# A change to a kernel

A Trainium2 kernel in Tile. Each change is traced through the code before it is run; then its result is given, and at the end why.

## The inputs

From the reference program:

~~~python
kernel_name = 'mk_seq_preln_d1_jaxref_r8_923712'
_drawn_inputs = setup_inputs
def setup_inputs(seed: int=0):
    np.random.seed(seed)
    _w = jnp.asarray
    def _L0_attn_setup():
        import jax, jax.numpy as jnp
        import numpy as np
        D_MODEL = 128
        D_STATE = 16
        D_CONV = 4
        EXPAND = 2
        D_INNER = EXPAND * D_MODEL
        DT_RANK = (D_MODEL + 15) // 16
        BATCH = 2
        SEQLEN = 256
        key = jax.random.key(seed)
        ks = jax.random.split(key, 8)
        s = lambda k, shape, scale: jax.random.normal(k, shape, dtype=jnp.float32) * scale
        return {'x': s(ks[0], (BATCH, SEQLEN, D_MODEL), 1.0), 'W_in': s(ks[1], (D_MODEL, 2 * D_INNER), D_MODEL ** (-0.5)), 'conv_w': s(ks[2], (D_INNER, 1, D_CONV), 0.3), 'conv_b': jnp.zeros((D_INNER,), dtype=jnp.float32), 'W_x': s(ks[3], (D_INNER, DT_RANK + 2 * D_STATE), D_INNER ** (-0.5)), 'W_dt': s(ks[4], (DT_RANK, D_INNER), 2.0 * DT_RANK ** (-0.5)), 'b_dt': s(ks[5], (D_INNER,), 0.1), 'A_log': jnp.log(jnp.tile(jnp.arange(1, D_STATE + 1, dtype=jnp.float32), (D_INNER, 1))), 'D': jnp.ones((D_INNER,), dtype=jnp.float32), 'W_out': s(ks[6], (D_INNER, D_MODEL), D_INNER ** (-0.5))}
    _L0_attn_in = _L0_attn_setup()
    def _L0_ffn_setup():
        import jax, jax.numpy as jnp
        import numpy as np
        B, T, C = (4, 256, 128)
        E, FF, TOPK = (8, 256, 2)
        key = jax.random.key(seed)
        k1, k2, k3, k4 = jax.random.split(key, 4)
        s_in = 1.0 / np.sqrt(C)
        s_ff = 1.0 / np.sqrt(FF)
        return {'x': jax.random.normal(k1, (B, T, C), dtype=jnp.float32), 'gate_w': jax.random.normal(k2, (E, C), dtype=jnp.float32) * s_in, 'w1': jax.random.normal(k3, (E, FF, C), dtype=jnp.float32) * s_in, 'w2': jax.random.normal(k4, (E, C, FF), dtype=jnp.float32) * s_ff}
    _L0_ffn_in = _L0_ffn_setup()
    _d = {'L0_attn_x': _L0_attn_in['x'], 'L0_attn_W_in': _L0_attn_in['W_in'], 'L0_attn_conv_w': _L0_attn_in['conv_w'], 'L0_attn_conv_b': _L0_attn_in['conv_b'], 'L0_attn_W_x': _L0_attn_in['W_x'], 'L0_attn_W_dt': _L0_attn_in['W_dt'], 'L0_attn_b_dt': _L0_attn_in['b_dt'], 'L0_attn_A_log': _L0_attn_in['A_log'], 'L0_attn_D': _L0_attn_in['D'], 'L0_attn_W_out': _L0_attn_in['W_out'], 'L0_ffn_gate_w': _L0_ffn_in['gate_w'], 'L0_ffn_w1': _L0_ffn_in['w1'], 'L0_ffn_w2': _L0_ffn_in['w2']}
    _x0 = _d['L0_attn_x']
    _d['L0_attn_x'] = jax.random.normal(jax.random.fold_in(jax.random.key(seed), 1), (32, 256, 128), dtype=_x0.dtype)
    del _x0
    return _d
def setup_inputs(seed=0):
    import zlib
    import numpy as np
    out = dict(_drawn_inputs(seed))
    spreads = {'L0_attn_conv_b': (0.0, 0.1), 'L0_attn_D': (1.0, 0.2)}
    factors = {'L0_attn_b_dt': 3.332}
    for name, (base, spread) in spreads.items():
        noise = np.random.default_rng([zlib.crc32(name.encode()), seed]).standard_normal(out[name].shape)
        drawn = base * np.exp(spread * noise) if base else spread * noise
        out[name] = jnp.asarray(drawn.astype(out[name].dtype))
    for name, factor in factors.items():
        out[name] = (out[name] * factor).astype(out[name].dtype)
    return out
~~~

## The kernel

This version passes the check below. Lines that stand in the diff are not repeated here, as marked.

~~~python
from contextlib import ExitStack
import concourse.bass as bass
import concourse.tile as tile
from concourse import mybir
from concourse.masks import make_identity
from concourse._compat import with_exitstack
F32 = mybir.dt.float32
F32R = mybir.dt.float32r
AF = mybir.ActivationFunctionType
ALU = mybir.AluOpType
AX = mybir.AxisListType
P = 128
BPT = 2
L = 256
TOK = BPT * L
Q = TOK // P
DI = 256
DC = DI // P
NS = 16
NP = NS // 2
RK = 8
KC = 4
PADL = 4
E = 8
FF = 256
# ... lines 26 to 48 stand in the diff
    tc: tile.TileContext,
    x: bass.AP,
    w_in: bass.AP,
    conv_w: bass.AP,
    conv_b: bass.AP,
    w_x: bass.AP,
    w_dt: bass.AP,
    b_dt: bass.AP,
    a_log: bass.AP,
    d_skip: bass.AP,
    w_out: bass.AP,
# ... lines 60 to 65 stand in the diff
    NT = x.shape[0] // TOK
    PSUM = bass.MemoryType.PSUM
    DRAM = bass.MemoryType.DRAM
    cp = ctx.enter_context(tc.tile_pool(name="const", bufs=1))
    pw = ctx.enter_context(tc.tile_pool(name="pw", bufs=2))
    ps_y = ctx.enter_context(tc.tile_pool(name="ps_y", bufs=1, space=PSUM))
    ps_u = ctx.enter_context(tc.tile_pool(name="ps_u", bufs=1, space=PSUM))
    ps_d = ctx.enter_context(tc.tile_pool(name="ps_d", bufs=1, space=PSUM))
    ps_w = ctx.enter_context(tc.tile_pool(name="ps_w", bufs=4, space=PSUM))
    dram = ctx.enter_context(tc.tile_pool(name="dram", bufs=2, space=DRAM))
    xq = x.rearrange("(n q p) d -> n p q d", q=Q, p=P)
    oq = out.rearrange("(n q p) d -> n p q d", q=Q, p=P)
# ... lines 78 to 100 stand in the diff
    def psw(name):
# ... lines 102 to 133 stand in the diff
            nc.gpsimd.memset(t.bitcast(F32)[:, :, :PADL], 0.0)
        for t in da_bufs:
            nc.gpsimd.memset(t[:, :, :, 0:1], 0.0)
        nc.vector.tensor_mul(
            cwb, cwb, w_in_sb[:, :DI].unsqueeze(1).to_broadcast([P, KC, DI])
# ... lines 139 to 150 stand in the diff
        nc.sync.dma_start(out=gt, in_=gate_t)
        split(gt_r, gt)
        for hf in range(2):
            w1h = big(f"w1h{hf}").rearrange("p c (e f) -> p (c e) f", f=FF)
            es = slice(hf * E // 2, (hf + 1) * E // 2)
# ... lines 156 to 171 stand in the diff
        mv = d["mv"] = pw.tile([P, Q, 2], F32, tag="mv", name=f"mv_{what}{i}")
        for q in range(Q):
# ... lines 174 to 214 stand in the diff
        k = 0
        for a, b in PARTS:
            for j in range(KC):
                nc.tensor.matmul(
                    pcv,
                    wc_r[a][:, j, c * P : (c + 1) * P],
                    xt1_r[b][:, :, o + j : o + j + L],
                    start=(k == 0),
# ... lines 223 to 234 stand in the diff
                    pd[s * HR : (s + 1) * HR, :L],
                    wx_sb[:, c, :],
                    d["u", c][:, s * L : (s + 1) * L],
                    start=(c == 0),
# ... lines 239 to 256 stand in the diff
                    pg[:, hf, :],
                    xt1_r[a][:, s, PADL + hf * P : PADL + (hf + 1) * P],
                    wr_r[b],
# ... lines 260 to 297 stand in the diff
            n = 2 * p + m
            nc.scalar.activation(
                da_of(i, k)[:, m, :, 1:], de[:, :, 1:], AF.Exp, scale=a_sb[:, c, n : n + 1]
            )
    rows = {}
    def load_rows(i, k, what):
        _, p = pair(k)
        nb, o = (NB, 0) if what == "b" else (NC_, NS)
        back = nb if what == "b" else nb - 1
        if NP <= k < NP + back:
            rows[what, i, k] = rows[what, i, STEPS - 1 - k]
            return
        r = pw.tile([P, 2, TOK], F32, tag=f"r{what}", name=f"r{what}_{i}_{k}", bufs=nb)
        o += 2 * p
        nc.sync.dma_start(
# ... lines 313 to 319 stand in the diff
        d = st[i]
        db = d["db"] = ps_d.tile([P, 2, TOK], F32, tag="db", name=f"db_{i}_{k}")
        nc.vector.tensor_mul(
            db, d["du"].unsqueeze(1).to_broadcast([P, 2, TOK]), rows["b", i, k]
        )
    def scan(i, k):
        d = st[i]
        h = d["h", k] = pw.tile([P, 2, TOK], F32, tag="h", name=f"h_{i}_{k}", bufs=NH)
        nc.vector.tensor_tensor_scan(
            flat(h),
            da_of(i, k).rearrange("p a b c -> p (a b c)"),
            flat(d["db"]),
            0.0,
# ... lines 333 to 377 stand in the diff
            for c in range(DC):
                nc.tensor.matmul(
                    po[:, q, :],
                    d["yt", c][:, q * P : (q + 1) * P],
                    wo_sb[:, c, :],
# ... lines 383 to 407 stand in the diff
                    psc[:, q, :],
                    d["xt"][a][:, q * P : (q + 1) * P],
                    gt_r[b],
# ... lines 411 to 445 stand in the diff
        sm = pw.tile([P, Q], F32, tag="sm", name=f"sm_{i}")
# ... lines 447 to 466 stand in the diff
        pe = d["pe", e] = psw(f"pe_{i}_{e}").rearrange("p (q d) -> p q d", q=Q)
        for q in range(Q):
            for f in range(FC):
                nc.tensor.matmul(
                    pe[:, q, :],
                    hs[:, f, q * P : (q + 1) * P],
                    w2_sb[:, e, f, :],
# ... lines 474 to 552 stand in the diff
    L0_attn_conv_w,
    L0_attn_conv_b,
    L0_attn_W_x,
    L0_attn_W_dt,
    L0_attn_b_dt,
    L0_attn_A_log,
    L0_attn_D,
    L0_attn_W_out,
    L0_ffn_gate_w,
    L0_ffn_w1,
    L0_ffn_w2,
):
    import numpy as np
    import concourse.bacc as bacc
    from concourse.bass_utils import run_bass_kernel_spmd
# ... lines 568 to 573 stand in the diff
        "conv_w": np.asarray(L0_attn_conv_w).reshape(DI, KC).T,
        "conv_b": per_channel(L0_attn_conv_b),
        "w_x": np.asarray(L0_attn_W_x),
        "w_dt": np.asarray(L0_attn_W_dt),
        "b_dt": np.asarray(L0_attn_b_dt).reshape(1, DI),
        "a_log": per_channel(L0_attn_A_log),
        "d_skip": per_channel(L0_attn_D),
        "w_out": np.asarray(L0_attn_W_out),
# ... lines 582 to 587 stand in the diff
    args = [
        nc.dram_tensor(k, v.shape, mybir.dt.from_np(v.dtype), kind="ExternalInput").ap()
        for k, v in arrays.items()
    ]
    o = nc.dram_tensor("out", arrays["in_x"].shape, F32, kind="ExternalOutput").ap()
    with tile.TileContext(nc) as tc:
        mamba_moe_kernel(tc, *args, o)
    r = run_bass_kernel_spmd(nc, [arrays], core_ids=[0])
    return r.results[0]["out"].reshape(np.shape(L0_attn_x))
~~~

## The check

Each version is built for the chip and then run in the instruction-level simulator with its race detector on. The run must end, and the outputs must be finite and agree with the reference within bounds. A version can fail by a data race, a semaphore race, a deadlock, NaN or inf, wrong values, a read of memory that it has not written, or a refusal by the build. The simulator fills memory that was never written with NaN and refuses most reads of bytes that still belong to an earlier tile. Tile gives a tile its slot at its first write; tiles of one tag take their slots in the order in which the code first writes them, while other ready work may be reordered; a deadlock over slots is found when the kernel is built.

## Change 1, to the kernel above

~~~diff
--- before.py
+++ after.py
@@ -26,23 +26,48 @@
 FC = FF // P
 EPS = 1e-5
 STEPS = DC * NP
+TINY = 1.1754943508222875e-38
+HR = 64
 DT0 = 2 * NS
-ONE = DT0 + RK
-HR = 64
+ONE = DT0 + 3 * RK
 EXP_SET = "natural_log_exp_and_others"
 NDA = 9
 NB = 4
 NC_ = 4
 NH = 3
 NHS = 8
-ON_ACT = (0, 1, 2, 7)
-T_YSUM, T_INPUT, T_SCAN = 0.0, 0.1, 0.55
-DECAYS_AT = {
-    0: -2.0, 1: -1.8, 2: -1.0, 3: -0.8, 4: 0.0, 5: 0.2, 6: 1.0, 7: 1.2, 8: 2.3,
-    9: 3.0, 10: 3.2, 11: 4.6, 12: 4.8, 13: 12.0, 14: 13.0, 15: 13.2,
+ON_ACT = (0, 1, 2, 6, 7)
+TIMES = {
+    "ldx": -26.0, "st1": -23.3, "rs1": -22.6, "mr1": -21.7, "ap1": -21.6, "tr1": -15.6,
+    "hi1": -15.5, "lo1": -14.9, "cv0": -13.6, "cv1": -12.6, "u0": -11.2, "u1": -11.1,
+    "wx": -11.0, "sb": -10.5, "bcd": -10.4, "rh": -9.6, "rl": -9.3, "gp0": -8.6, "gp1": -8.4,
+    "gs0": -8.3, "gs1": -8.0, "zz": -7.0, "ab0": -6.7, "ab1": -6.6, "ex": -5.2, "ep": -5.0,
+    "kk": -4.5, "ln": -4.3, "lk": -4.2, "de0": -3.2, "de1": -3.0,
+    "dk0": -2.0, "dk1": -1.8, "dk2": -1.0, "dk3": -0.8, "dk4": 0.0, "dk5": 0.2, "dk6": 1.0,
+    "dk7": 1.2, "dk8": 2.3, "dk9": 3.0, "dk10": 3.2, "dk11": 4.0, "dk12": 4.7, "dk13": 12.0,
+    "dk14": 13.0, "dk15": 13.2,
+    "du0": 0.05, "du1": 8.05, "ud0": 0.6, "ud1": 8.6, "yz0": 9.2, "yz1": 17.2, "yt0": 9.8,
+    "yt1": 17.7, "ye0": 10.0, "ye1": 17.9,
+    "ldr": 14.0, "op": 18.4, "x2": 19.2, "st2": 19.4, "rs2": 19.7, "mr2": 20.2, "ap2": 20.1,
+    "tr2": 20.9, "hi2": 21.0, "lo2": 21.5, "gt": 22.0, "sc": 22.4, "r0": 22.6, "r1": 23.4,
+    "r2": 23.8, "r3": 24.4, "r4": 24.6, "rx": 27.0, "rw": 27.6, "sto": 35.0,
 }
-IN_AT = (21.5, 22.5, 23.5, 24.3, 24.7, 25.3, 25.7, 26.5)
-OUT_AT = (26.7, 27.6, 28.6, 29.6, 30.6, 31.6, 32.6, 33.6)
+IN_AT = (21.6, 22.5, 23.5, 24.3, 24.7, 25.3, 25.7, 26.1)
+OUT_AT = (26.9, 27.9, 28.6, 29.6, 30.6, 31.6, 32.6, 33.6)
+for _e in range(E):
+    for _f in range(FC):
+        TIMES[f"wi{_e}{_f}"] = IN_AT[_e] + 0.1 * _f
+        TIMES[f"si{_e}{_f}"] = IN_AT[_e] + 0.2 + 0.1 * _f
+    TIMES[f"wo{_e}"] = OUT_AT[_e]
+    TIMES[f"as{_e}"] = TIMES[f"ad{_e}"] = max(OUT_AT[_e] + 0.6, 27.7)
+    TIMES[f"aa{_e}"] = max(OUT_AT[_e] + 0.9, 28.0)
+for _k in range(STEPS):
+    TIMES[f"in{_k}"] = _k + 0.1
+    TIMES[f"sc{_k}"] = _k + 0.55
+    TIMES[f"cm{_k}"] = _k + 0.6
+    TIMES[f"ys{_k}"] = _k + 2.0
+    TIMES[f"rb{_k}"] = max(_k - NB, -4) + 0.6 if _k < NP else _k - NB + 0.6
+    TIMES[f"rc{_k}"] = max(_k - NC_, -4) + 1.6 if _k < NP else _k - NC_ + 1.6
 @with_exitstack
 def mamba_moe_kernel(
     ctx: ExitStack,
@@ -60,6 +85,7 @@
     gate_t: bass.AP,
     w1_t: bass.AP,
     w2_t: bass.AP,
+    marks: bass.AP,
     out: bass.AP,
 ):
     nc = tc.nc
@@ -78,23 +104,23 @@
     ident = cp.tile([P, P], F32, name="ident")
     cb_sb = cp.tile([P, DC], F32, name="cb_sb")
     wx_sb = cp.tile([P, DC, HR], F32, name="wx_sb")
-    one_sb = cp.tile([P, 1], F32, name="one_sb")
-    wdt_sb = cp.tile([P, DI], F32, name="wdt_sb")
+    marks_sb = cp.tile([P, 3], F32, name="marks_sb")
     a_sb = cp.tile([P, DC, NS], F32, name="a_sb")
-    dd_sb = cp.tile([P, DC, P], F32, name="dd_sb")
+    dsk_sb = cp.tile([P, DC], F32, name="dsk_sb")
     mhalf = cp.tile([P, Q], F32, name="mhalf")
-    before = cp.tile([P, E, E], F32, name="before")
+    thr = cp.tile([P, E, E], F32, name="thr")
     wo_sb = cp.tile([P, DC, P], F32, name="wo_sb")
     w2_sb = cp.tile([P, E, FC, P], F32, name="w2_sb")
     wc_r = [cp.tile([P, KC, DI], F32R, name=f"wc_r{k}") for k in range(2)]
     wr_r = [cp.tile([P, DI], F32R, name=f"wr_r{k}") for k in range(2)]
     w1_r = [cp.tile([P, E, FF], F32R, name=f"w1_r{k}") for k in range(2)]
     gt_r = [cp.tile([P, E], F32R, name=f"gt_r{k}") for k in range(2)]
+    wdt_r = cp.tile([P, BPT, DI], F32R, name="wdt_r")
     xt1_r = [cp.tile([P, BPT, PADL + L], F32R, name=f"xt1_r{k}") for k in range(2)]
     da_bufs = [cp.tile([P, 2, BPT, L], F32, name=f"da_{k}") for k in range(NDA)]
     PARTS = ((0, 1), (1, 0), (0, 0))
-    def split(parts, src, eng=None):
-        (eng or nc.vector).tensor_copy(parts[0], src)
+    def split(parts, src):
+        nc.vector.tensor_copy(parts[0], src)
         nc.vector.tensor_tensor(parts[1], src, parts[0].bitcast(F32), ALU.subtract)
     def flat(t):
         return t.rearrange("p a b -> p (a b)")
@@ -102,32 +128,37 @@
         return ps_w.tile([P, TOK], F32, tag="w", name=name)
     def big(name):
         return pw.tile([P, DC, TOK], F32, tag="hs", name=name, bufs=NHS)
-    st = {}
-    todo = []
-    def at(time, piece):
-        todo.append((time, len(todo), piece))
+    st = {i: {} for i in range(NT)}
     def load_x(i, what):
-        t = pw.tile([P, Q, P], F32, tag="x", name=f"x{what}_{i}", bufs=2)
+        t = st[i]["x"] = pw.tile([P, Q, P], F32, tag="x", name=f"x{what}_{i}", bufs=2)
         nc.sync.dma_start(out=t, in_=xq[i])
-        return t
     def setup_first():
-        st[0] = {"x": load_x(0, "a")}
+        load_x(0, "a")
         w_in_sb = big("w_in")[:, 0, :]
         nc.sync.dma_start(out=w_in_sb, in_=w_in)
         cwb = big("cwb").rearrange("p c (k d) -> p (c k) d", d=DI)
         nc.scalar.dma_start(out=cwb, in_=conv_w.unsqueeze(0).to_broadcast([P, KC, DI]))
         nc.scalar.dma_start(out=cb_sb, in_=conv_b)
+        nc.scalar.dma_start(out=marks_sb, in_=marks)
         nc.gpsimd.memset(wx_sb, 0.0)
         wx_v = w_x.rearrange("(c p) n -> p c n", p=P)
         nc.sync.dma_start(out=wx_sb[:, :, :DT0], in_=wx_v[:, :, RK:])
-        nc.sync.dma_start(out=wx_sb[:, :, DT0 : DT0 + RK], in_=wx_v[:, :, :RK])
-        for r in (DT0, HR + DT0):
-            nc.sync.dma_start(out=wdt_sb[r : r + RK, :], in_=w_dt)
-            nc.sync.dma_start(out=wdt_sb[r + RK : r + RK + 1, :], in_=b_dt)
+        for r in range(3):
+            nc.sync.dma_start(
+                out=wx_sb[:, :, DT0 + r * RK : DT0 + (r + 1) * RK], in_=wx_v[:, :, :RK]
+            )
+        wdt = big("wdt").rearrange("p c (s d) -> p (c s) d", d=DI)[:, :BPT, :]
+        nc.gpsimd.memset(wdt, 0.0)
+        for s in range(BPT):
+            for r in range(3):
+                o = s * HR + DT0 + r * RK
+                nc.sync.dma_start(out=wdt[o : o + RK, s, :], in_=w_dt)
+            for r in range(2):
+                o = s * HR + ONE + r
+                nc.sync.dma_start(out=wdt[o : o + 1, s, :], in_=b_dt)
         al = pw.tile([P, DC, NS], F32, tag="sm0", name="al", bufs=1)
         nc.scalar.dma_start(out=al, in_=a_log)
-        dsk = pw.tile([P, DC], F32, tag="sm1", name="dsk", bufs=1)
-        nc.scalar.dma_start(out=dsk, in_=d_skip)
+        nc.scalar.dma_start(out=dsk_sb, in_=d_skip)
         nc.gpsimd.memset(mhalf, -0.5)
         make_identity(nc, ident)
         for t in xt1_r:
@@ -139,12 +170,13 @@
         )
         split(wc_r, cwb)
         split(wr_r, w_in_sb[:, DI:])
-        nc.vector.tensor_add(one_sb, ident[:, ONE : ONE + 1], ident[:, HR + ONE : HR + ONE + 1])
-        nc.scalar.preload_act_table_set(EXP_SET)
+        wdt_h = big("wdt_h").rearrange("p c (s d) -> p (c s) d", d=DI)[:, :BPT, :].bitcast(F32R)
+        nc.vector.tensor_copy(wdt_h, wdt)
+        nc.vector.scalar_tensor_tensor(
+            wdt_r, wdt_h.bitcast(F32), marks_sb[:, 2:3], wdt, ALU.mult, ALU.add
+        )
         nc.scalar.activation(a_sb, al, AF.Exp)
         nc.vector.tensor_scalar_mul(a_sb, a_sb, -1.0)
-        for c in range(DC):
-            nc.vector.tensor_scalar_mul(dd_sb[:, c, :], ident, dsk[:, c : c + 1])
     def setup_rest():
         nc.sync.dma_start(out=wo_sb, in_=w_out.rearrange("(c p) m -> p c m", p=P))
         gt = pw.tile([P, E], F32, tag="sm0", name="gt", bufs=1)
@@ -156,16 +188,27 @@
             nc.sync.dma_start(out=w1h, in_=w1_t[:, es, :])
             split([t[:, es, :] for t in w1_r], w1h)
         nc.sync.dma_start(out=w2_sb, in_=w2_t)
-        nc.gpsimd.memset(before, 1.0)
+        nc.gpsimd.memset(thr, -TINY)
         nc.gpsimd.affine_select(
-            out=before,
-            in_=before,
+            out=thr,
+            in_=thr,
             compare_op=ALU.is_gt,
             fill=0.0,
             base=0,
             pattern=[[1, E], [-1, E]],
             channel_multiplier=0,
         )
+    pieces = {}
+    def piece(name, *args):
+        def add(fn):
+            pieces[name] = lambda i: fn(i, *args)
+            return fn
+        return add
+    table = [None]
+    def need(which):
+        if which == "exp" and table[0] != "exp":
+            nc.scalar.preload_act_table_set(EXP_SET)
+        table[0] = which
     def ln_stats(i, src, what):
         d = st[i]
         sta = pw.tile([P, Q, 6], F32, tag="st", name=f"st_{what}{i}")
@@ -174,41 +217,62 @@
             nc.vector.bn_stats(sta[:, q, :], src[:, q, :])
         for q in range(Q):
             nc.vector.bn_aggr(mv[:, q, :], sta[:, q, :])
-        ve = pw.tile([P, Q], F32, tag="ve", name=f"ve_{what}{i}")
+        ve = d["ve"] = pw.tile([P, Q], F32, tag="ve", name=f"ve_{what}{i}")
         nc.vector.tensor_scalar_add(ve, mv[:, :, 1], EPS)
-        rs = d["rs"] = pw.tile([P, Q], F32, tag="rs", name=f"rs_{what}{i}")
-        nc.gpsimd.tensor_tensor(rs, ve, mhalf, ALU.pow)
+    def ln_rs(i, what):
+        rs = st[i]["rs"] = pw.tile([P, Q], F32, tag="rs", name=f"rs_{what}{i}")
+        nc.gpsimd.tensor_tensor(rs, st[i]["ve"], mhalf, ALU.pow)
+    def ln_mr(i, what):
+        d = st[i]
+        mr = d["mr"] = pw.tile([P, Q], F32, tag="mr", name=f"mr_{what}{i}")
+        nc.vector.scalar_tensor_tensor(mr, d["mv"][:, :, 0], -1.0, d["rs"], ALU.mult, ALU.mult)
     def ln_apply(i, src, what):
         d = st[i]
-        mr = pw.tile([P, Q], F32, tag="mr", name=f"mr_{what}{i}")
-        nc.vector.scalar_tensor_tensor(mr, d["mv"][:, :, 0], -1.0, d["rs"], ALU.mult, ALU.mult)
         xn = d["xn"] = pw.tile([P, Q, P], F32, tag="xn", name=f"xn_{what}{i}", bufs=1)
         for q in range(Q):
             nc.scalar.activation(
                 xn[:, q, :],
                 src[:, q, :],
                 AF.Identity,
-                bias=mr[:, q : q + 1],
+                bias=d["mr"][:, q : q + 1],
                 scale=d["rs"][:, q : q + 1],
             )
     def transposes(dst, src):
         for q in range(Q):
             nc.tensor.transpose(dst[:, q * P : (q + 1) * P], src[:, q, :], ident)
-    def load_in(i):
-        st[i] = {"x": load_x(i, "a")}
-    def norm1(i):
+    @piece("ldx")
+    def _(i):
+        if i > 0:
+            load_x(i, "a")
+    @piece("st1")
+    def _(i):
         ln_stats(i, st[i]["x"], "a")
-    def norm1_apply(i):
+    @piece("rs1")
+    def _(i):
+        ln_rs(i, "a")
+    @piece("mr1")
+    def _(i):
+        ln_mr(i, "a")
+    @piece("ap1")
+    def _(i):
         ln_apply(i, st[i]["x"], "a")
-    def norm1_t(i):
-        pt = psw(f"pt_a{i}")
+    @piece("tr1")
+    def _(i):
+        pt = st[i]["pt"] = psw(f"pt_a{i}")
         transposes(pt, st[i]["xn"])
-        v = pt.rearrange("p (s t) -> p s t", s=BPT)
+    @piece("hi1")
+    def _(i):
+        v = st[i]["pt"].rearrange("p (s t) -> p s t", s=BPT)
         nc.scalar.copy(xt1_r[0][:, :, PADL:], v)
+    @piece("lo1")
+    def _(i):
+        v = st[i]["pt"].rearrange("p (s t) -> p s t", s=BPT)
         nc.vector.tensor_tensor(
             xt1_r[1][:, :, PADL:], v, xt1_r[0].bitcast(F32)[:, :, PADL:], ALU.subtract
         )
-    def conv(i, c):
+    @piece("cv0", 0)
+    @piece("cv1", 1)
+    def _(i, c):
         pc = st[i]["pc", c] = psw(f"pc_{i}_{c}")
         pcv = pc.rearrange("p (s t) -> p s t", s=BPT)
         o = PADL - KC + 1
@@ -223,12 +287,16 @@
                     stop=(k == 3 * KC - 1),
                 )
                 k += 1
-    def silu_u(i, c):
+    @piece("u0", 0)
+    @piece("u1", 1)
+    def _(i, c):
+        need("silu")
         u = st[i]["u", c] = pw.tile([P, TOK], F32, tag="u", name=f"u_{i}_{c}", bufs=3)
-        nc.scalar.activation(u, st[i].pop(("pc", c)), AF.Silu, bias=cb_sb[:, c : c + 1])
-    def project(i):
-        d = st[i]
-        pd = psw(f"pd_{i}")
+        nc.scalar.activation(u, st[i]["pc", c], AF.Silu, bias=cb_sb[:, c : c + 1])
+    @piece("wx")
+    def _(i):
+        d = st[i]
+        pd = d["pd"] = psw(f"pd_{i}")
         for c in range(DC):
             for s in range(BPT):
                 nc.tensor.matmul(
@@ -239,18 +307,32 @@
                     stop=(c == DC - 1),
                     skip_group_check=True,
                 )
-        s_sb = d["s"] = pw.tile([P, L], F32, tag="s", name=f"s_{i}", bufs=1)
-        nc.scalar.activation(s_sb, pd[:, :L], AF.Identity, bias=one_sb)
-        bc = d["bc"] = dram.tile([DT0, TOK], F32, tag="bc", name=f"bc_{i}")
+    @piece("sb")
+    def _(i):
+        s_sb = st[i]["s"] = pw.tile([P, L], F32, tag="s", name=f"s_{i}", bufs=1)
+        nc.scalar.activation(s_sb, st[i]["pd"][:, :L], AF.Identity, bias=marks_sb[:, 0:1])
+    @piece("bcd")
+    def _(i):
+        bc = st[i]["bc"] = dram.tile([DT0, TOK], F32, tag="bc", name=f"bc_{i}")
         for s in range(BPT):
             nc.sync.dma_start(
-                out=bc[:, s * L : (s + 1) * L], in_=s_sb[s * HR : s * HR + DT0, :]
+                out=bc[:, s * L : (s + 1) * L], in_=st[i]["s"][s * HR : s * HR + DT0, :]
             )
-    def gates(i, s):
-        d = st[i]
-        if s == 0:
-            d["g"] = pw.tile([P, Q, DI], F32, tag="g", name=f"g_{i}")
-        pg = psw(f"pg_{i}_{s}").rearrange("p (h d) -> p h d", h=L // P)
+    @piece("rh")
+    def _(i):
+        rh = st[i]["rh"] = pw.tile([P, L], F32R, tag="rh", name=f"rh_{i}", bufs=1)
+        nc.scalar.copy(rh, st[i]["s"])
+    @piece("rl")
+    def _(i):
+        d = st[i]
+        r = d["r"] = pw.tile([P, L], F32R, tag="r", name=f"r_{i}", bufs=1)
+        nc.vector.scalar_tensor_tensor(
+            r, d["rh"].bitcast(F32), marks_sb[:, 1:2], d["s"], ALU.mult, ALU.add
+        )
+    @piece("gp0", 0)
+    @piece("gp1", 1)
+    def _(i, s):
+        pg = st[i]["pg", s] = psw(f"pg_{i}_{s}").rearrange("p (h d) -> p h d", h=L // P)
         for hf in range(L // P):
             for k, (a, b) in enumerate(PARTS):
                 nc.tensor.matmul(
@@ -260,38 +342,63 @@
                     start=(k == 0),
                     stop=(k == 2),
                 )
-        nc.scalar.activation(d["g"][:, s * (L // P) : (s + 1) * (L // P), :], pg, AF.Silu)
-    def delta_z(i):
-        d = st[i]
-        z = d["z"] = [psw(f"pz_{i}_{k}").rearrange("p (c t) -> p c t", c=DC) for k in range(BPT)]
-        for c in range(DC):
-            for k in range(BPT):
-                r = slice(k * HR + DT0, k * HR + ONE + 1)
+    @piece("gs0", 0)
+    @piece("gs1", 1)
+    def _(i, s):
+        need("silu")
+        d = st[i]
+        if s == 0:
+            d["g"] = pw.tile([P, Q, DI], F32, tag="g", name=f"g_{i}")
+        nc.scalar.activation(
+            d["g"][:, s * (L // P) : (s + 1) * (L // P), :], d["pg", s], AF.Silu
+        )
+    @piece("zz")
+    def _(i):
+        d = st[i]
+        for s in range(BPT):
+            z = d["z", s] = psw(f"pz_{i}_{s}").rearrange("p (c t) -> p c t", c=DC)
+            for c in range(DC):
                 nc.tensor.matmul(
-                    z[k][:, c, :], wdt_sb[r, c * P : (c + 1) * P], d["s"][r, :], start=True, stop=True
+                    z[:, c, :], wdt_r[:, s, c * P : (c + 1) * P], d["r"], start=True, stop=True
                 )
-        t = d["t"] = pw.tile([P, DC, TOK], F32, tag="t", name=f"t_{i}", bufs=1)
-        for k in range(BPT):
-            nc.scalar.activation(t[:, :, k * L : (k + 1) * L], z[k], AF.Abs)
-    def delta_exp(i):
-        d = st[i]
-        nc.scalar.preload_act_table_set(EXP_SET)
-        nc.scalar.activation(d["t"], d["t"], AF.Exp, scale=-1.0)
-        de = d["de"] = pw.tile([P, DC, TOK], F32, tag="de", name=f"de_{i}")
-        nc.scalar.activation(de, d["t"], AF.Identity, bias=1.0)
-        nc.vector.scalar_tensor_tensor(d["t"], de, 1.0, d["t"], ALU.subtract, ALU.subtract)
-    def delta_ln(i):
+    @piece("ab0", 0)
+    @piece("ab1", 1)
+    def _(i, s):
+        d = st[i]
+        if s == 0:
+            d["t"] = pw.tile([P, DC, TOK], F32, tag="t", name=f"t_{i}", bufs=1)
+        nc.scalar.activation(d["t"][:, :, s * L : (s + 1) * L], d["z", s], AF.Abs)
+    @piece("ex")
+    def _(i):
+        need("exp")
+        nc.scalar.activation(st[i]["t"], st[i]["t"], AF.Exp, scale=-1.0)
+    @piece("ep")
+    def _(i):
+        de = st[i]["de"] = pw.tile([P, DC, TOK], F32, tag="de", name=f"de_{i}")
+        nc.scalar.activation(de, st[i]["t"], AF.Identity, bias=1.0)
+    @piece("kk")
+    def _(i):
+        t = st[i]["t"]
+        nc.vector.scalar_tensor_tensor(t, st[i]["de"], 1.0, t, ALU.subtract, ALU.subtract)
+    @piece("ln")
+    def _(i):
+        need("exp")
+        nc.scalar.activation(st[i]["de"], st[i]["de"], AF.Ln)
+    @piece("lk")
+    def _(i):
         de = st[i]["de"]
-        nc.scalar.activation(de, de, AF.Ln)
-        nc.vector.tensor_tensor(de, de, st[i]["t"], ALU.subtract)
-    def delta(i, k):
-        de = st[i]["de"][:, :, k * L : (k + 1) * L]
-        nc.vector.scalar_tensor_tensor(de, st[i]["z"][k], 0.0, de, ALU.max, ALU.add)
+        nc.gpsimd.tensor_tensor(de, de, st[i]["t"], ALU.subtract)
+    @piece("de0", 0)
+    @piece("de1", 1)
+    def _(i, s):
+        de = st[i]["de"][:, :, s * L : (s + 1) * L]
+        nc.vector.scalar_tensor_tensor(de, st[i]["z", s], 0.0, de, ALU.max, ALU.add)
     def pair(k):
         return k // NP, (k % NP if k < NP else STEPS - 1 - k)
     def da_of(i, k):
         return da_bufs[(i * STEPS + k) % NDA]
     def decays(i, k):
+        need("exp")
         c, p = pair(k)
         de = st[i]["de"][:, c, :].rearrange("p (s t) -> p s t", s=BPT)
         for m in range(2):
@@ -313,7 +420,9 @@
             out=r, in_=st[i]["bc"][o : o + 2, :].unsqueeze(0).to_broadcast([P, 2, TOK])
         )
         rows[what, i, k] = r
-    def drive(i, c):
+    @piece("du0", 0)
+    @piece("du1", 1)
+    def _(i, c):
         du = st[i]["du"] = ps_u.tile([P, TOK], F32, tag="du", name=f"du_{i}_{c}")
         nc.vector.tensor_mul(du, st[i]["de"][:, c, :], st[i]["u", c])
     def inputs(i, k):
@@ -333,45 +442,63 @@
             ALU.mult,
             ALU.add,
         )
+    def weigh(i, k):
+        h = st[i]["h", k]
         nc.gpsimd.tensor_tensor(h, h, rows["c", i, k], ALU.mult)
+    @piece("ud0", 0)
+    @piece("ud1", 1)
+    def _(i, c):
+        ud = st[i]["ud"] = st[i]["u", c]
+        nc.scalar.activation(ud, ud, AF.Copy, scale=dsk_sb[:, c : c + 1])
+    def onto_y(y, src, first, last):
+        for q in range(Q):
+            nc.tensor.matmul(
+                y[:, q, :],
+                src[:, q * P : (q + 1) * P],
+                ident,
+                is_transpose=True,
+                start=(first and q == 0),
+                stop=last,
+                skip_group_check=True,
+            )
     def ysum(i, k):
         d = st[i]
         c, p = pair(k)
         if k % NP == 0:
-            y = d["y"] = ps_y.tile([P, Q, P], F32, tag="y", name=f"y_{i}_{c}")
-            for q in range(Q):
-                nc.tensor.matmul(
-                    y[:, q, :],
-                    d["u", c][:, q * P : (q + 1) * P],
-                    dd_sb[:, c, :],
-                    start=(q == 0),
-                    stop=False,
-                    skip_group_check=True,
-                )
+            d["y"] = ps_y.tile([P, Q, P], F32, tag="y", name=f"y_{i}_{c}")
+            onto_y(d["y"], d["ud"], True, False)
         h = d.pop(("h", k))
         for m in range(2):
-            for q in range(Q):
-                nc.tensor.matmul(
-                    d["y"][:, q, :],
-                    h[:, m, q * P : (q + 1) * P],
-                    ident,
-                    is_transpose=True,
-                    start=False,
-                    stop=(k % NP == NP - 1 and m == 1),
-                    skip_group_check=True,
-                )
-    def gate(i, c):
-        d = st[i]
-        yz = d["yz"] = pw.tile([P, Q, P], F32, tag="yz", name=f"yz_{i}_{c}", bufs=1)
-        nc.vector.tensor_mul(yz, d["y"], d["g"][:, :, c * P : (c + 1) * P])
-    def gate_t_(i, c):
-        pt = psw(f"pyt_{i}_{c}")
+            onto_y(d["y"], h[:, m, :], False, k % NP == NP - 1 and m == 1)
+    for k in range(STEPS):
+        piece(f"dk{k}", k)(decays)
+        piece(f"rb{k}", k, "b")(load_rows)
+        piece(f"rc{k}", k, "c")(load_rows)
+        piece(f"in{k}", k)(inputs)
+        piece(f"sc{k}", k)(scan)
+        piece(f"cm{k}", k)(weigh)
+        piece(f"ys{k}", k)(ysum)
+    @piece("yz0", 0)
+    @piece("yz1", 1)
+    def _(i, c):
+        d = st[i]
+        yz = d["yz"] = d["g"][:, :, c * P : (c + 1) * P]
+        nc.vector.tensor_mul(yz, d["y"], yz)
+    @piece("yt0", 0)
+    @piece("yt1", 1)
+    def _(i, c):
+        pt = st[i]["pyt", c] = psw(f"pyt_{i}_{c}")
         transposes(pt, st[i]["yz"])
+    @piece("ye0", 0)
+    @piece("ye1", 1)
+    def _(i, c):
         yt = st[i]["yt", c] = pw.tile([P, TOK], F32, tag=f"yt{c}", name=f"yt_{i}_{c}", bufs=1)
-        nc.scalar.copy(yt, pt)
-    def load_res(i):
-        st[i]["x"] = load_x(i, "c")
-    def out_proj(i):
+        nc.scalar.copy(yt, st[i]["pyt", c])
+    @piece("ldr")
+    def _(i):
+        load_x(i, "c")
+    @piece("op")
+    def _(i):
         d = st[i]
         po = d["po"] = psw(f"po_{i}").rearrange("p (q d) -> p q d", q=Q)
         for q in range(Q):
@@ -383,25 +510,42 @@
                     start=(c == 0),
                     stop=(c == DC - 1),
                 )
-    def norm2(i):
+    @piece("x2")
+    def _(i):
         d = st[i]
         x2 = d["x2"] = pw.tile([P, Q, P], F32, tag="x2", name=f"x2_{i}", bufs=2)
         nc.vector.tensor_add(x2, d["x"], d["po"])
-        ln_stats(i, x2, "c")
-    def norm2_apply(i):
+    @piece("st2")
+    def _(i):
+        ln_stats(i, st[i]["x2"], "c")
+    @piece("rs2")
+    def _(i):
+        ln_rs(i, "c")
+    @piece("mr2")
+    def _(i):
+        ln_mr(i, "c")
+    @piece("ap2")
+    def _(i):
         ln_apply(i, st[i]["x2"], "c")
-    def norm2_t(i):
-        d = st[i]
-        pt = psw(f"pt_c{i}")
-        transposes(pt, d["xn"])
-        xt = d["xt"] = [
+    @piece("tr2")
+    def _(i):
+        pt = st[i]["pt"] = psw(f"pt_c{i}")
+        transposes(pt, st[i]["xn"])
+    @piece("hi2")
+    def _(i):
+        d = st[i]
+        d["xt"] = [
             pw.tile([P, TOK], F32R, tag=f"xt{k}", name=f"xt{k}_{i}", bufs=1) for k in range(2)
         ]
-        nc.scalar.copy(xt[0], pt)
-        nc.vector.tensor_tensor(xt[1], pt, xt[0].bitcast(F32), ALU.subtract)
-    def router_scores(i):
-        d = st[i]
-        psc = psw(f"psc_{i}")[:, : Q * E].rearrange("p (q e) -> p q e", q=Q)
+        nc.scalar.copy(d["xt"][0], d["pt"])
+    @piece("lo2")
+    def _(i):
+        d = st[i]
+        nc.vector.tensor_tensor(d["xt"][1], d["pt"], d["xt"][0].bitcast(F32), ALU.subtract)
+    @piece("gt")
+    def _(i):
+        d = st[i]
+        psc = d["psc"] = psw(f"psc_{i}")[:, : Q * E].rearrange("p (q e) -> p q e", q=Q)
         for q in range(Q):
             for k, (a, b) in enumerate(PARTS):
                 nc.tensor.matmul(
@@ -411,35 +555,44 @@
                     start=(k == 0),
                     stop=(k == 2),
                 )
-        s = d["sc"] = pw.tile([P, Q, E], F32, tag="sc", name=f"sc_{i}")
-        nc.vector.tensor_copy(s, psc)
-    def router_rank(i, part):
+    @piece("sc")
+    def _(i):
+        s = st[i]["sc"] = pw.tile([P, Q, E], F32, tag="sc", name=f"sc_{i}")
+        nc.vector.tensor_copy(s, st[i]["psc"])
+    @piece("r0")
+    def _(i):
         d = st[i]
         s = d["sc"]
-        s_j = s.unsqueeze(2).to_broadcast([P, Q, E, E])
-        s_e = s.unsqueeze(3).to_broadcast([P, Q, E, E])
-        if part == 0:
-            eq = d["eq"] = pw.tile([P, Q, E, E], F32, tag="eq", name=f"eq_{i}", bufs=1)
-            nc.vector.tensor_tensor(eq, s_j, s_e, ALU.is_equal)
-        elif part == 1:
-            eq = d["eq"]
-            nc.vector.tensor_mul(eq, eq, before.unsqueeze(1).to_broadcast([P, Q, E, E]))
-        elif part == 2:
-            gtr = d["gtr"] = pw.tile([P, Q, E, E], F32, tag="gtr", name=f"gtr_{i}", bufs=1)
-            nc.vector.tensor_tensor(gtr, s_j, s_e, ALU.is_gt)
-        elif part == 3:
-            nc.vector.tensor_add(d["gtr"], d["gtr"], d["eq"])
-        elif part == 4:
-            rank = d["rank"] = pw.tile([P, Q, E], F32, tag="rank", name=f"rank_{i}")
-            nc.vector.tensor_reduce(rank, d["gtr"], AX.X, ALU.add)
-        else:
-            mx = pw.tile([P, Q], F32, tag="mx", name=f"mx_{i}")
-            nc.vector.tensor_reduce(mx, s, AX.X, ALU.max)
-            ex = d["ex"] = pw.tile([P, Q, E], F32, tag="ex", name=f"ex_{i}")
-            nc.vector.tensor_sub(ex, s, mx.unsqueeze(2).to_broadcast([P, Q, E]))
-    def router_exp(i):
+        df = d["df"] = pw.tile([P, Q, E, E], F32, tag="df", name=f"df_{i}", bufs=1)
+        nc.gpsimd.tensor_tensor(
+            df,
+            s.unsqueeze(2).to_broadcast([P, Q, E, E]),
+            s.unsqueeze(3).to_broadcast([P, Q, E, E]),
+            ALU.subtract,
+        )
+    @piece("r1")
+    def _(i):
+        df = st[i]["df"]
+        nc.vector.tensor_tensor(df, df, thr.unsqueeze(1).to_broadcast([P, Q, E, E]), ALU.is_gt)
+    @piece("r2")
+    def _(i):
+        rank = st[i]["rank"] = pw.tile([P, Q, E], F32, tag="rank", name=f"rank_{i}")
+        nc.vector.tensor_reduce(rank, st[i]["df"], AX.X, ALU.add)
+    @piece("r3")
+    def _(i):
+        mx = st[i]["mx"] = pw.tile([P, Q], F32, tag="mx", name=f"mx_{i}")
+        nc.vector.tensor_reduce(mx, st[i]["sc"], AX.X, ALU.max)
+    @piece("r4")
+    def _(i):
+        d = st[i]
+        ex = d["ex"] = pw.tile([P, Q, E], F32, tag="ex", name=f"ex_{i}")
+        nc.vector.tensor_sub(ex, d["sc"], d["mx"].unsqueeze(2).to_broadcast([P, Q, E]))
+    @piece("rx")
+    def _(i):
+        need("exp")
         nc.scalar.activation(st[i]["ex"], st[i]["ex"], AF.Exp)
-    def router_weights(i):
+    @piece("rw")
+    def _(i):
         d = st[i]
         cw = d["cw"] = pw.tile([P, Q, E], F32, tag="cw", name=f"cw_{i}")
         nc.vector.scalar_tensor_tensor(cw, d["rank"], 2.0, d["ex"], ALU.is_lt, ALU.mult)
@@ -447,20 +600,23 @@
         nc.vector.tensor_reduce(sm, cw, AX.X, ALU.add)
         nc.vector.reciprocal(sm, sm)
         nc.vector.tensor_mul(cw, cw, sm.unsqueeze(2).to_broadcast([P, Q, E]))
-    def moe_in(i, e):
-        d = st[i]
-        hs = d["hs", e] = big(f"hs_{i}_{e}")
-        for f in range(FC):
-            pf = psw(f"pf_{i}_{e}_{f}")
-            for k, (a, b) in enumerate(PARTS):
-                nc.tensor.matmul(
-                    pf,
-                    w1_r[a][:, e, f * P : (f + 1) * P],
-                    d["xt"][b],
-                    start=(k == 0),
-                    stop=(k == 2),
-                )
-            nc.scalar.activation(hs[:, f, :], pf, AF.Silu)
+    def moe_in(i, e, f):
+        d = st[i]
+        pf = d["pf", e, f] = psw(f"pf_{i}_{e}_{f}")
+        for k, (a, b) in enumerate(PARTS):
+            nc.tensor.matmul(
+                pf,
+                w1_r[a][:, e, f * P : (f + 1) * P],
+                d["xt"][b],
+                start=(k == 0),
+                stop=(k == 2),
+            )
+    def moe_silu(i, e, f):
+        need("silu")
+        d = st[i]
+        if f == 0:
+            d["hs", e] = big(f"hs_{i}_{e}")
+        nc.scalar.activation(d["hs", e][:, f, :], d["pf", e, f], AF.Silu)
     def moe_out(i, e):
         d = st[i]
         hs = d.pop(("hs", e))
@@ -474,79 +630,46 @@
                     start=(f == 0),
                     stop=(f == FC - 1),
                 )
+    def moe_scale(i, e):
+        d = st[i]
+        so = d["so", e] = pw.tile([P, Q, P], F32, tag="so", name=f"so_{i}_{e}", bufs=1)
+        for q in range(Q):
+            nc.scalar.activation(
+                so[:, q, :], d["pe", e][:, q, :], AF.Copy, scale=d["cw"][:, q, e : e + 1]
+            )
+    def moe_sum(i, e):
+        x2 = st[i]["x2"]
+        nc.gpsimd.tensor_tensor(x2, x2, st[i]["so", e], ALU.add)
     def moe_add(i, e):
         d = st[i]
-        x2, cw = d["x2"], d["cw"]
-        pe = d.pop(("pe", e))
+        x2, cw, pe = d["x2"], d["cw"], d["pe", e]
+        for q in range(Q):
+            nc.vector.scalar_tensor_tensor(
+                x2[:, q, :], pe[:, q, :], cw[:, q, e : e + 1], x2[:, q, :], ALU.mult, ALU.add
+            )
+    for e in range(E):
+        for f in range(FC):
+            piece(f"wi{e}{f}", e, f)(moe_in)
+            piece(f"si{e}{f}", e, f)(moe_silu)
+        piece(f"wo{e}", e)(moe_out)
         if e in ON_ACT:
-            sc = pw.tile([P, Q, P], F32, tag="sco", name=f"sco_{i}_{e}", bufs=1)
-            for q in range(Q):
-                nc.scalar.activation(
-                    sc[:, q, :], pe[:, q, :], AF.Copy, scale=cw[:, q, e : e + 1]
-                )
-            nc.gpsimd.tensor_tensor(x2, x2, sc, ALU.add)
+            piece(f"as{e}", e)(moe_scale)
+            piece(f"aa{e}", e)(moe_sum)
         else:
-            for q in range(Q):
-                nc.vector.scalar_tensor_tensor(
-                    x2[:, q, :], pe[:, q, :], cw[:, q, e : e + 1], x2[:, q, :], ALU.mult, ALU.add
-                )
-    def store(i):
+            piece(f"ad{e}", e)(moe_add)
+    @piece("sto")
+    def _(i):
         nc.sync.dma_start(out=oq[i], in_=st[i]["x2"])
         del st[i]
-    at(-100, setup_first)
-    at(-9.0, setup_rest)
-    for i in range(NT):
-        o = i * STEPS
-        def on(time, fn, *args, o=o, i=i):
-            at(o + time, lambda: fn(i, *args))
-        if i > 0:
-            on(-26.0, load_in)
-        on(-23.3, norm1)
-        on(-21.6, norm1_apply)
-        on(-15.4, norm1_t)
-        on(-12.9, conv, 0)
-        on(-11.9, conv, 1)
-        on(-11.0, silu_u, 0)
-        on(-10.9, silu_u, 1)
-        on(-10.6, project)
-        on(-8.6, gates, 0)
-        on(-8.4, gates, 1)
-        on(-5.9, delta_z)
-        on(-5.0, delta_exp)
-        on(-4.2, delta_ln)
-        on(-3.6, delta, 0)
-        on(-3.3, delta, 1)
-        for k in range(STEPS):
-            on(DECAYS_AT[k], decays, k)
-            on(max(k - NB, -4) + 0.6 if k < NP else k - NB + 0.6, load_rows, k, "b")
-            on(max(k - NC_, -4) + 1.6 if k < NP else k - NC_ + 1.6, load_rows, k, "c")
-            if k % NP == 0:
-                on(k + T_INPUT - 0.05, drive, k // NP)
-            on(k + T_INPUT, inputs, k)
-            on(k + T_SCAN, scan, k)
-            on(k + 2 + T_YSUM, ysum, k)
-        for c in range(DC):
-            e = (c + 1) * NP
-            on(e + 1.2, gate, c)
-            on(e + 1.8, gate_t_, c)
-        on(14.0, load_res)
-        on(18.4, out_proj)
-        on(19.2, norm2)
-        on(20.3, norm2_apply)
-        on(21.0, norm2_t)
-        on(21.6, router_scores)
-        for k in range(6):
-            on(22.2 + 0.4 * k, router_rank, k)
-        on(27.9, router_exp)
-        on(27.95, router_weights)
-        for e in range(E):
-            on(IN_AT[e], moe_in, e)
-            on(OUT_AT[e], moe_out, e)
-            on(max(OUT_AT[e] + 0.7, 28.0), moe_add, e)
-        on(35.0, store)
+    todo = [(i * STEPS + TIMES[n], i, n) for i in range(NT) for n in pieces]
     with tc.manual_schedule():
-        for _, _, piece in sorted(todo, key=lambda v: v[:2]):
-            piece()
+        setup_first()
+        rest = False
+        for t, i, n in sorted(todo):
+            if t > -9.0 and not rest:
+                setup_rest()
+                rest = True
+            pieces[n](i)
 def kernel(
     L0_attn_x,
     L0_attn_W_in,
@@ -568,6 +691,11 @@
     def per_channel(a):
         a = np.asarray(a)
         return np.moveaxis(a.reshape((DC, P) + a.shape[1:]), 0, 1)
+    marks = np.zeros((BPT, HR, 3), np.float32)
+    marks[:, ONE : ONE + 2, 0] = 1.0
+    marks[:, DT0 + RK : DT0 + 2 * RK, 1] = -1.0
+    marks[:, DT0 + 2 * RK : DT0 + 3 * RK, 2] = -1.0
+    marks[:, ONE + 1, 2] = -1.0
     arrays = {
         "x": np.asarray(L0_attn_x).reshape(-1, P),
         "w_in": np.asarray(L0_attn_W_in),
@@ -582,6 +710,7 @@
         "gate_t": np.asarray(L0_ffn_gate_w).T,
         "w1_t": np.transpose(np.asarray(L0_ffn_w1), (2, 0, 1)),
         "w2_t": np.transpose(np.asarray(L0_ffn_w2).reshape(E, P, FC, P), (3, 0, 2, 1)),
+        "marks": marks.reshape(P, 3),
     }
     arrays = {f"in_{k}": np.ascontiguousarray(v) for k, v in arrays.items()}
     nc = bacc.Bacc("TRN2", target_bir_lowering=False, num_devices=1)
~~~

### Trace

1. The hunks in diff order.
 - Constants: `ONE` becomes 56; `ON_ACT` gains 6; `TIMES`, `IN_AT` and `OUT_AT` set the issue order.
 - Tiles: `marks_sb`, `dsk_sb`, `thr` and `wdt_r` replace `one_sb`, `dd_sb`, `before` and `wdt_sb`.
 - Setup: `wdt` and `wdt_h` take two tiles of tag "hs"; the dt columns are loaded three times.
 - Layer norm: split into stats, rs, mr and apply; `mr` now travels through `d["mr"]` (tag "mr").
 - Projection: `rh` and `r` (F32R), whole-partition matmul for z.
 - Delta: single pieces; `lk` moves to gpsimd.
 - Scan: `weigh` is separate; the skip term is scaled in place in `u` and transposed onto y.
 - Gate: `yz` in place in `g`.
 - Router: `df` against `thr`.
 - MoE: matmul and Silu are separate pieces; tag "w" tiles live longer; "so" replaces "sco".
 - Driver: `sorted(todo)` over `(time, i, name)`.
 - Host: the `marks` array.

2. Registration. `pieces[name] = lambda i: fn(i, *args)` closes over the arguments of one `piece` call, so `cv0` and `cv1` keep c=0 and c=1. `add` returns `fn`, so stacked decorators work. "sc" and "sc0" are different keys. Each registered name has an entry in `TIMES`, including `as6`/`aa6` for ON_ACT and `ad3..5` for the others.

3. Rows of the dt split. DT0=32 and RK=8, so the copies stand at 32..39, 40..47 and 48..55, and the ones at 56 and 57. HR is 64, so both halves fit in 128 partitions. `marks[...,1]` is -1 at 40..47: r there is s minus its rounded part. `marks[...,2]` is -1 at 48..55 and 57: the weights there are the remainder. The products are hi·hi, lo·hi, hi·lo, and the bias as hi+lo. The rows of the other half in `wdt` are zero by `memset(wdt, 0.0)`. `wx_sb` is cleared too, so s is finite everywhere. This closes.

4. Legality. The gpsimd additions (`lk`, `weigh`, `r0`, `moe_sum`) name only SBUF tiles, which matters because the Trainium skill's PSUM page bars GpSimd from PSUM. `db`, `du`, `y` and the z tiles are touched by Vector, Scalar and TensorE only. No Vector instruction here takes two PSUM tensors: `inputs` reads `du` from PSUM and the rows from SBUF.

5. Router. `df = s_j - s_e` is compared with `thr`. `affine_select` keeps -TINY where e-j is above 0 and writes 0 elsewhere. An equal score gives 0 > -TINY, which is true for an earlier j, and 0 > 0, false for a later one. That is the old tie break. A difference below -TINY stays false.

6. Slots of the scan. h (3 slots): sc_k at k+0.55, last read ys_k at k+2.0, while sc_{k+3} is at k+3.55. u (3 slots): u0 and u1 of tile i+1 come at 4.8 and 4.9. By then u0 of tile i was last read by ys0 at 2.0, and u1 waits for ys8 at 10.0, so three are live. `ud0` at 0.6 follows `du0` at 0.05, and `ud1` at 8.6 follows `du1` at 8.05 and precedes ys8. y: yz0 at 9.2 lies between ys7 (9.0) and ys8 (10.0).

7. Tag "w" has 4 slots. In time relative to tile i: z tiles of i+1 live from 9.0 to 12.8/13.0. `wi60` of i-1 is at 9.7, `wi61` at 9.8, `yt0` at 9.8, `si60` at 9.9. Are five tiles wanted at 9.8? Yes: two z, two pf and pyt. The slot that the last writer needs comes free by `si60` on ScalarE, which needs nothing from that writer; if other ready work can pass, this is a delay. What `manual_schedule` permits is not in the printed lines, so this stays a possible stop and not a certain one.

8. Layer norm order. First norm: st1 -23.3, rs1 -22.6, mr1 -21.7, ap1 -21.6; `d["mr"]` is written before it is read. Second norm: st2 19.4, rs2 19.7, `"mr2": 20.2, "ap2": 20.1`. `ap2` is issued before `mr2`. At that moment, which tile does `bias=d["mr"][:, q : q + 1]` name? The last assignment to `st[i]["mr"]` was mr1's, so it is `mr_a{i}`. `mr_c{i}` is made afterwards and nobody reads it. The bias of the second norm would be that of the first, a wrong value if the kernel ran.

9. This read also stretches the life of `mr_a{i}` from -21.6 to 20.1. Tag "mr" lies in `pw` with bufs=2. NT is 32·256/512 = 16. Writers in order: mr_a0 at -21.7, mr_a1 at 16-21.7 = -5.7, mr_a2 at 32-21.7 = 10.3, mr_c0 at 20.2. mr_a0 is released by ap2 of tile 0 at 20.1, and mr_a1 by ap2 of tile 1 at 36.1. At 10.3 both slots are held, so mr_a2 must wait for ap2 of tile 0 or 1.

10. Could ap2 of tile 0 go ahead while mr_a2 waits? It writes `xn_c0`, tag "xn", bufs=1. The code writes `xn_a2` first, in ap1 of tile 2 at 32-21.6 = 10.4, and tiles of one tag are first written in code order. `xn_a2` is computed with bias mr_a2. So mr_a2 waits for ap2 of tile 0, that waits for xn_a2, and xn_a2 waits for mr_a2. Tile 1's ap2 at 36.1 lies behind the same xn order. With strict code order the cycle is shorter: x2 of tile 0 at 19.2 stands behind mr_a2 on VectorE. Reordering of ready work does not break it.

11. Remaining places. `rs` is not stretched: ap2 reads `rs_c`, set at 19.7. `g` (2 slots) is written by gs0 at 16i-8.3 and last read by yt1 at 16i+17.7. g of tile i+2 comes at 16i+23.7, so two slots suffice. "so" has one slot with `as`/`aa` in pairs; as0 and aa0 are at 27.7 and 28.0, as1 at 28.5.

12. Weighing. The slot cycle mr_a2, xn_a2, ap2 of tile 0 holds for any order that keeps the tag order, and is met while the kernel is built. The wrong bias of step 8 would show only in a run, which does not come about. The fifth "w" tile is a lesser doubt of the same kind. The forecast is a deadlock over slots at build.

Verdict before the run: it deadlocks (chance of passing: 3 in 100).

### Result

The version deadlocked.

~~~text
DeadlockException: Deadlock detected!
Tile mr_a2_614 (needed by I-615, InstTensorScalarPtr from kernel.py::228) is waiting for a slot of tag 'mr' of pool 'pw' (bufs=2); all of that tag's slots are held by mr_a0_175, mr_a1_291.
Tile rb_0_15_646 (needed by I-647, InstDMACopy from kernel.py::419) is waiting for a slot of tag 'rb' of pool 'pw' (bufs=4); all of that tag's slots are held by rb_0_12_546, rb_0_13_588, rb_0_14_624, rb_0_4_346.
If the tiles on a line above must be live at the same time, raise bufs= for their tag or give some of them another tag.
  line 722, in kernel: with tile.TileContext(nc) as tc:
~~~

## Trying a fix

Steps 8 to 10 found this fault: mr_a2_614 lacks a slot because `"mr2": 20.2` follows `"ap2": 20.1`, so mr_a0_175 and mr_a1_291 stay held. The rb_0_15_646 line is downstream: rb_0_4_346 awaits `in11`. The repair must put `mr2` before `ap2`.

~~~diff
--- before.py
+++ after.py
@@ -49,5 +49,5 @@
     "du0": 0.05, "du1": 8.05, "ud0": 0.6, "ud1": 8.6, "yz0": 9.2, "yz1": 17.2, "yt0": 9.8,
     "yt1": 17.7, "ye0": 10.0, "ye1": 17.9,
-    "ldr": 14.0, "op": 18.4, "x2": 19.2, "st2": 19.4, "rs2": 19.7, "mr2": 20.2, "ap2": 20.1,
+    "ldr": 14.0, "op": 18.4, "x2": 19.2, "st2": 19.4, "rs2": 19.7, "mr2": 20.1, "ap2": 20.2,
     "tr2": 20.9, "hi2": 21.0, "lo2": 21.5, "gt": 22.0, "sc": 22.4, "r0": 22.6, "r1": 23.4,
     "r2": 23.8, "r3": 24.4, "r4": 24.6, "rx": 27.0, "rw": 27.6, "sto": 35.0,
~~~

`ap2` now takes `mr_c`, so `mr_a` ends at `ap1` and two slots suffice; the second norm also gets its own bias. No tile is added. Row slots come free at `in11`. What remains is the five tiles of tag "w" near 9.8: `si60` can free one on ScalarE without `yt0`, so a delay is likelier than a cycle. Numerical faults hidden behind the build stop are the remaining risk. Chance of passing: 88 in 100.

The patched version passed the check.

The run confirms the swap: the build ends, and the outputs agree with the reference within bounds; the patched version was not run on a chip. The patch cures the fault for the check and also gives the second norm its own bias. It gives up no piece and no slot; only the issue order of `mr2` and `ap2` changes. The printed times show no other reader placed before its producer.

## Why change 1 failed

The deciding rule is the slot rule in the check's text: a tile takes its slot at its first write, and tiles of one tag are first written in code order, so ready work cannot lift `ap2` of tile 0 over `xn_a2`. VectorE's order closes the cycle a second way. Before the change, `mr` was a local of `ln_apply`, made just before its reads, so no older tile could stand under its name.

On a chip. The build stops while the instructions are being ordered, so no program exists and nothing reaches a chip.

The trace in hindsight. The forecast was right, and steps 8 to 10 decided it. The message names the waiting tile and both holders that step 9 forecast.

Step 4 is loose: "The gpsimd additions (`lk`, `weigh`, `r0`, `moe_sum`)". The products of `h` and the sum into `x2` already ran on gpsimd; only `lk`, the score comparison's first operation (now `r0`) and, as `ON_ACT` gains 6, the sum of expert 6 moved from Vector to gpsimd.

Step 7 left a doubt about five "w" tiles at 9.8, resting on what `manual_schedule` permits. The patched version keeps those times and passes, so that doubt is settled for this check. Step 8's wrong bias was not run; the patched version does not have it.

To carry over. When a helper is cut into separately timed pieces that pass tiles through a dictionary, check that each producer's time comes before its reader's. A reader issued first picks up the older tile under that name, if there is one, so count how many of that tag are then live against its `bufs`.
